# A change to a kernel

A Trainium2 kernel in raw Bass. Each change is traced through the code before it is run; then its result is given, and at the end why.

## The inputs

From the reference program:

~~~python
kernel_name = 'mk_gps_d1_gnn_r8_85a073'
~~~

The reference program's inputs, by name, type and shape:

~~~text
x: float32 [1250, 1024]
src: int32 [41250]
dst: int32 [41250]
L0_gnn_W: float32 [1024, 1024]
L0_gnn_b: float32 [1024]
L0_mix_Wq: float32 [1024, 1024]
L0_mix_bq: float32 [1024]
L0_mix_Wk: float32 [1024, 1024]
L0_mix_bk: float32 [1024]
L0_mix_Wv: float32 [1024, 1024]
L0_mix_bv: float32 [1024]
L0_mix_Wo: float32 [1024, 1024]
L0_mix_bo: float32 [1024]
L0_ffn_w1_w: float32 [512, 1024]
L0_ffn_w1_s: float32 [512]
L0_ffn_w2_w: float32 [512, 1024]
L0_ffn_w2_s: float32 [512]
L0_ffn_h1_w: float32 [512, 512]
L0_ffn_h1_s: float32 [512]
L0_ffn_h2_w: float32 [512, 512]
L0_ffn_h2_s: float32 [512]
L0_ffn_w3_w: float32 [1024, 512]
L0_ffn_w3_s: float32 [1024]
~~~

## The kernel

This version passes the check below. Parts that the changes do not touch are left out, as marked.

~~~python
from contextlib import ExitStack
import concourse.bass as bass
from concourse import mybir
F32 = mybir.dt.float32
F32R = mybir.dt.float32r
BF16 = mybir.dt.bfloat16
F16 = mybir.dt.float16
I32 = mybir.dt.int32
U16 = mybir.dt.uint16
ALU = mybir.AluOpType
ACT = mybir.ActivationFunctionType
AX = mybir.AxisListType
RMAX = bass.bass_isa.ReduceOp.max
P = 128
N = 1250
D = 1024
HID = 512
E = 41250
NT = -(-N // P)
KD = D // P
KH = HID // P
HALF = 512
NCH = -(-E // P)
ROWS_P, ROWS_T = 108, 3
NCH_PAD = 336
STATIC_CHUNKS = 6
EXTRA_CHUNKS = 2
WIN = 16
WCOLS = WIN * NT
NWIN = NT * P // WIN
WPT = P // WIN
CHUNKS = [(0, 418), (418, 416), (834, 416)]
RING = 10
STAGE = 3
EXACT_COUNT = 4096
LN_EPS = 1e-5
DEN_EPS = 1e-6
NEVER = 4095
BIG = 400.0
KV0, Q0, G0, M0, A0, B0, C0, D0, E0 = 0, 32, 48, 64, 72, 80, 88, 92, 96
NSLICE = 104
GATED = [(2 * s + f, c) for s in range(2) for c in range(3) for f in range(2)]
def rows(t):
    return min(P, N - t * P)
# ... lines 45 to 63 left out
UNIT = units()
NBANK = 3
SLAB_END = {KV0 + KD * s + KD - 1: UNIT["kv", s, NT - 1] for s in range(4)}
# ... lines 67 to 70 left out
def windows_of(step):
    if 10 <= step < 40:
        return [2 * (step - 10), 2 * (step - 10) + 1]
    if 40 <= step < 60:
        return [20 + step]
    return []
def tile_ended(step):
    return [w // WPT for w in windows_of(step) if w % WPT == WPT - 1]
def build(nc, x, src_cols, dst_cols, dst_rows, wslices, wo, bkv, bq, gb, bo, scales, w3s, out):
    with ExitStack() as ctx:
        def sb(name, shape, dt, where=ctx):
            return where.enter_context(nc.sbuf_tensor(name, shape, dt))
        def sem(name):
            return ctx.enter_context(nc.semaphore(name))
        PS = ctx.enter_context(nc.psum_tensor("PS", [P, 8, 512], F32))
        act_t = sb("act_t", [P, 2, KD, N], F32R)
# ... lines 87 to 90 left out
        st_blk = sb("st_blk", [P, KD, P], F32)
# ... lines 92 to 98 left out
        cmx = sb("cmx", [P, 16], F32)
        big_i = sb("big_i", [P, 1], I32)
        bounds = sb("bounds", [P, 2 * NWIN], I32)
        wo_sb = sb("wo_sb", [P, 2, 512], F32)
        ph_in = sb("ph_in", [P, 2, N // 2], F32)
        with ExitStack() as r2:
            oh_src = sb("oh_src", [P, 2, STATIC_CHUNKS, P], BF16, r2)
            oh_dst = sb("oh_dst", [P, 2, STATIC_CHUNKS, WCOLS], BF16, r2)
            ex_src = sb("ex_src", [P, EXTRA_CHUNKS, P], BF16, r2)
            ex_dst = sb("ex_dst", [P, EXTRA_CHUNKS, WCOLS], BF16, r2)
            ctile = sb("ctile", [P, 2, P, NT], U16, r2)
            keys = sb("keys", [P, NCH_PAD, 2], F32, r2)
            kcur = sb("kcur", [P, 2, STATIC_CHUNKS, 2], F32, r2)
            kvt = sb("kvt", [P, 2, 512], F32, r2)
# ... lines 113 to 119 left out
            csum = sb("csum", [P, 2, P], F32, r2)
        with ExitStack() as r2:
            hs = sb("hs", [P, 2, NT, 512], F32R, r2)
# ... lines 123 to 145 left out
            rec = sb("rec", [P, 2, 418], F32, r3)
            phiq = sb("phiq", [P, 2, N], F32, r3)
        with ExitStack() as r3:
            ctu = sb("ctu", [P, P, NT], U16, r3)
            cf = sb("cf", [P, 2, NT, P], F32R, r3)
            clo = sb("clo", [P, NT, P], F32R, r3)
            xh = sb("xh", [P, 2, 512], F32, r3)
            gt = sb("gt", [P, 512], F32, r3)
            gb_sb = sb("gb_sb", [P, 2, 512], F32, r3)
# ... lines 155 to 157 left out
        hb = sb("hb", [P, 2, 418], F32)
        w3s_sb = sb("w3s_sb", [P, D], F32)
        phin_d = nc.dram_tensor("phin_d", [KD, P, N], F32, kind="Internal").ap()
        ct_d = nc.dram_tensor("ct_d", [NT, P, P * NT], U16, kind="Internal").ap()
        x1_d = nc.dram_tensor("x1_d", [N, D], F32, kind="Internal").ap()
        x2_d = nc.dram_tensor("x2_d", [N, D], F32, kind="Internal").ap()
        acc_full = sem("acc_full")
# ... lines 165 to 195 left out
        csum_ready = sem("csum_ready")
# ... lines 197 to 212 left out
        big_ready = sem("big_ready")
        hs_hi = sem("hs_hi")
        hs_lo = sem("hs_lo")
        ctu_in = sem("ctu_in")
        cf_ready = sem("cf_ready")
        clo_ready = sem("clo_ready")
        gb_in = sem("gb_in")
        xh_in = [sem(f"xh_in{i}") for i in range(2)]
        x1_ready = sem("x1_ready")
        x1_stored = [sem(f"x1_stored{i}") for i in range(2)]
        wo_in = [sem(f"wo_in{i}") for i in range(2)]
        m_hi = sem("m_hi")
        ph_loaded = [sem(f"ph_loaded{i}") for i in range(2)]
        ph_hi = sem("ph_hi")
        ph_lo = sem("ph_lo")
        xr_in = [sem(f"xr_in{i}") for i in range(2)]
# ... lines 229 to 240 left out
        def bank(i):
            return i % NBANK
        def wait_read(eng, i):
            eng.wait_ge(acc_free[bank(i)], i // NBANK + 1)
        def wait_full(eng, i):
            eng.wait_ge(acc_full, i + 1)
        def slice_ready(k):
            return k + 1 if k < M0 else k + 1 - KD
        def wait_released(eng, k):
            if k in SLAB_END:
                wait_full(eng, SLAB_END[k])
            else:
                eng.wait_ge(w_used, k + 1 - sum(e < k for e in SLAB_END))
        def slot(k):
            return k % RING
        def xrows(d, t):
            return d[t * P:t * P + rows(t), :]
        block = ctx.enter_context(nc.Block())
        @block.sync
        def _(sp):
# ... lines 261 to 275 left out
            def phin_store(f):
                sp.wait_ge(phin_ready, 3 * (f + 1))
                sp.dma_start(phin_d[f], phiq[:, f % 2, :]).then_inc(phin_stored[f % 2], 16)
            stored_tiles = 0
            for step in range(64):
                for dt in (tile_ended(step - 2) if step >= 2 else []):
                    sp.wait_ge(ct_ready, dt + 1)
                    sp.dma_start(ct_d[dt], ctile[:, dt % 2].rearrange("p a b -> p (a b)")).then_inc(ct_stored[dt % 2], 16)
                if step >= 40 and (step - 40) % 3 == 2 and (step - 40) // 3 >= 1:
                    phin_store((step - 40) // 3 - 1)
            phin_store(KD - 1)
            for b in range(2):
                sp.wait_ge(phin_stored[b], 16 * KD // 2)
                sp.wait_ge(ct_stored[b], 16 * NT // 2)
            def ctu_load(i):
                if i >= 1:
                    sp.wait_ge(clo_ready, i)
                sp.dma_start(ctu[:].rearrange("p a b -> p (a b)"), ct_d[i % NT]).then_inc(ctu_in, 16)
            def xh_load(i):
                half, t = divmod(i, NT)
                if i >= 2:
                    sp.wait_ge(x1_stored[i % 2], 16 * (i // 2))
                sp.dma_start(xh[0:rows(t), i % 2, :],
                             x[t * P:t * P + rows(t), half * 512:half * 512 + 512]).then_inc(xh_in[i % 2], 16)
            def gb_load(half):
                if half:
                    sp.wait_ge(x1_ready, NT)
                cols = slice(half * 512, half * 512 + 512)
                sp.dma_start(gb_sb[:, 0, :], gb[:, cols].to_broadcast([P, 512])).then_inc(gb_in, 16)
                sp.dma_start(gb_sb[:, 1, :], bo[:, cols].to_broadcast([P, 512])).then_inc(gb_in, 16)
            def wo_load(i):
                half, p = divmod(i, KD)
                if i >= 2:
                    wait_full(sp, UNIT["m", (i - 2) // KD, (i - 2) % KD])
                sp.dma_start(wo_sb[:, i % 2, :], wo[p, :, half * 512:half * 512 + 512]).then_inc(wo_in[i % 2], 16)
            def ph_load(i):
                if i >= 2:
                    sp.wait_ge(ph_lo, i - 1)
                p, h = divmod(i, 2)
                sp.dma_start(ph_in[:, i % 2, :], phin_d[p, :, h * (N // 2):(h + 1) * (N // 2)]).then_inc(ph_loaded[i % 2], 16)
            ctu_load(0)
            gb_load(0)
            xh_load(0)
            xh_load(1)
            for i in range(2 * NT):
                half, t = divmod(i, NT)
                if i == NT:
                    gb_load(1)
                    for p in range(KD):
                        wo_load(p)
                    ph_load(0)
                    ph_load(1)
                if i + 1 < 2 * NT:
                    ctu_load(i + 1)
                if i >= NT:
                    for j in range(2 * (t + 1), min(2 * (t + 1) + 2, 2 * KD)):
                        ph_load(j)
                sp.wait_ge(x1_ready, i + 1)
                sp.dma_start(x1_d[t * P:t * P + rows(t), half * 512:half * 512 + 512],
# ... lines 335 to 337 left out
            for b in range(2):
                sp.wait_ge(x1_stored[b], 16 * NT)
            sp.dma_start(w3s_sb[:], w3s.to_broadcast([P, D])).then_inc(w3s_in, 16)
            wo_load(KD)
            wo_load(KD + 1)
            def xr_load(i):
                half, t = divmod(i, NT)
                if i >= 2:
                    j = i - 2
                    if j < NT:
                        sp.wait_ge(x2h_stored[j % 2], 16 * (j // 2 + 1))
                    else:
                        sp.wait_ge(x2_stored[j % 2], 16 * ((j - NT) // 2 + 1))
                        sp.wait_ge(xn_ready, NT + j - NT + 1)
                if half == 0:
                    sp.dma_start(xr[0:rows(t), i % 2, 0:512], x1_d[t * P:t * P + rows(t), 0:512]).then_inc(xr_in[i % 2], 16)
                else:
                    sp.wait_ge(x2h_stored[t % 2], 16 * (t // 2 + 1))
                    sp.dma_start(xr[0:rows(t), i % 2, 0:512], x2_d[t * P:t * P + rows(t), 0:512]).then_inc(xr_in[i % 2], 16)
                    sp.dma_start(xr[0:rows(t), i % 2, 512:D], x1_d[t * P:t * P + rows(t), 512:D]).then_inc(xr_in[i % 2], 16)
            xr_load(0)
            xr_load(1)
            for i in range(2 * NT):
                half, t = divmod(i, NT)
                if i == 2:
                    for p in range(2, KD):
                        wo_load(KD + p)
                wait_read(sp, UNIT["mix", half, t])
                cols = slice(half * 512, half * 512 + 512)
# ... lines 367 to 370 left out
            def y_load(t):
                if t >= 2:
                    sp.wait_ge(y_stored[t % 2], 16 * (t // 2))
                sp.dma_start(xr[0:rows(t), t % 2, :], xrows(x2_d, t)).then_inc(y_in[t % 2], 16)
# ... lines 375 to 387 left out
        def _(pool):
            chain = [0]
            def link(ins):
                chain[0] += 1
                ins.then_inc(pool_chain, 1)
                pool.wait_ge(pool_chain, chain[0])
            slices = list(range(M0)) + list(range(A0, NSLICE))
            def load(n):
                pool.dma_start(stage[:, n % STAGE, :], wslices[n]).then_inc(stage_in[n % STAGE], 16)
# ... lines 397 to 401 left out
            def split(n):
                k = slices[n]
                pool.wait_ge(stage_in[n % STAGE], 16 * (n // STAGE + 1))
                if k >= RING:
                    wait_released(pool, k - RING)
                nc.gpsimd.tensor_copy(ring[:, slot(k), 0, :], stage[:, n % STAGE, :]).then_inc(w_hi, 1)
                pool.wait_ge(w_hi, n + 1)
                nc.gpsimd.tensor_tensor(ring[:, slot(k), 1, :], stage[:, n % STAGE, :],
                                        ring[:, slot(k), 0, :].bitcast(F32), ALU.subtract).then_inc(w_ready, 1)
                if n + STAGE < len(slices):
                    pool.wait_ge(w_ready, n + 1)
                    load(n + STAGE)
# ... lines 414 to 422 left out
            nc.gpsimd.iota(thr[:], [[WIN, NWIN]], base=0, channel_multiplier=0,
                           allow_small_or_imprecise_dtypes=True).then_inc(consts, 1)
            pool.wait_ge(score_ready, 1)
            nc.gpsimd.partition_all_reduce(sall[:], smax[:], P, RMAX).then_inc(bounds_max, 1)
# ... lines 427 to 433 left out
        def _(act):
            def ln_root(i):
                act.wait_ge(var_ready, i + 1)
                nc.scalar.activation(ln[0:rows(i % NT), i % 2, 1:2], ln[0:rows(i % NT), i % 2, 0:1],
                                     ACT.Sqrt).then_inc(std_ready, 1)
            def ln_apply(i):
                t = i % NT
                r = rows(t)
                act.wait_ge(rstd_ready, i + 1)
                if i >= 2:
                    act.wait_ge(tr_done, 2 * (i - 1))
                if i < NT:
                    to, of = xn[0:r, i % 2, :], xrow[0:r, i % 2, :]
                else:
                    to, of = xn2[0:r, i % 2, :], xr[0:r, i % 2, :]
                nc.scalar.activation(to, of, ACT.Identity, bias=ln[0:r, i % 2, 5:6],
                                     scale=ln[0:r, i % 2, 4:5]).then_inc(xn_ready, 1)
            def transposed_hi(i):
                t = i % NT
                for g in range(2):
                    act.wait_ge(tr_done, 2 * i + g + 1)
                    nc.scalar.activation(
                        act_t[:, 0, 4 * g:4 * g + 4, t * P:t * P + rows(t)],
                        PS[:, 5 + g, :].rearrange("p (a b) -> p a b", a=4)[:, :, 0:rows(t)],
                        ACT.Copy).then_inc(tr_hi, 1)
            def adj_out(w):
                dt, j = divmod(w, WPT)
                act.wait_ge(adj_done, w + 1)
                if j == 0 and dt >= 2:
                    act.wait_ge(ct_stored[dt % 2], 16 * (dt // 2))
                    act.wait_ge(csum_ready, dt - 1)
                nc.scalar.activation(
                    ctile[:, dt % 2, j * WIN:(j + 1) * WIN, :],
                    PS[:, 5 + w % 2, 0:WCOLS].rearrange("p (a b) -> p a b", a=WIN),
                    ACT.Copy).then_inc(cnt_ready, 1)
            for i in range(2):
                ln_root(i)
# ... lines 471 to 486 left out
            for g in range(2):
                o = slice(64 * g, 64 * g + 64)
                nc.scalar.activation(st_blk[o, :, o], s_ps[o, :, o], ACT.Copy).then_inc(st_ready, 1)
            for i in range(2):
                u = UNIT["z", i]
# ... lines 492 to 495 left out
                nc.scalar.activation(zblk[64:P, 4 * i:4 * i + 4, 64:P], z_ps[64:P, :, 64:P],
                                     ACT.Copy).then_inc(acc_free[bank(u)], 1)
            act.wait_ge(small_in, 32)
            for i in range(24):
# ... lines 500 to 510 left out
            def h_out(half, t):
                u = UNIT["h", half, t]
                wait_full(act, u)
                if half:
                    wait_full(act, UNIT["agg", 0, NT - 1])
                nc.scalar.activation(hs[0:rows(t), 0, t, :], PS[0:rows(t), bank(u), :], ACT.Copy,
                                     scale=dinv[0:rows(t), t:t + 1]).then_inc(hs_hi, 1)
            def cf_out(i):
                act.wait_ge(ctu_in, 16 * (i + 1))
                if i >= 2:
                    wait_full(act, UNIT["agg", (i - 2) // NT, (i - 2) % NT])
                nc.scalar.activation(cf[:, i % 2], ctu[:].rearrange("p a b -> p b a"), ACT.Copy).then_inc(cf_ready, 1)
            act.wait_ge(deg_copied, 1)
            nc.scalar.activation(deg[:, 1, :], deg[:, 0, :], ACT.Sqrt).then_inc(root_deg, 1)
            act.wait_ge(dinv_ready, 1)
            for b in range(2):
                act.wait_ge(ct_stored[b], 16 * NT // 2)
            for t in range(NT):
                h_out(0, t)
            cf_out(0)
            for t in range(NT):
                cf_out(t + 1)
            for t in range(NT):
                h_out(1, t)
            def m_out(half, p):
                u = UNIT["m", half, p]
                wait_full(act, u)
                to = m1[:, 0, p, :] if half else ring[:, slot(M0 + p), 0, :]
                nc.scalar.activation(to, PS[:, bank(u), :], ACT.Copy).then_inc(m_hi, 1)
            wait_full(act, UNIT["h", 1, NT - 1])
            for p in range(KD):
                m_out(0, p)
            def ph_split(i):
                p, h = divmod(i, 2)
                act.wait_ge(ph_loaded[i % 2], 16 * (i // 2 + 1))
                o = slice(h * (N // 2), (h + 1) * (N // 2))
                nc.scalar.activation(act_t[:, 0, p, o], ph_in[:, i % 2, :], ACT.Copy).then_inc(ph_hi, 1)
            for t in range(NT):
                if t + 1 < NT:
                    cf_out(NT + t + 1)
                for i in range(2 * t, min(2 * t + 2, 2 * KD)):
                    ph_split(i)
            wait_full(act, UNIT["agg", 1, NT - 1])
            for p in range(KD):
                m_out(1, p)
            for t in range(NT + 2):
# ... lines 557 to 561 left out
            for i, (f, c) in enumerate(GATED):
# ... lines 563 to 569 left out
                wait_read(act, UNIT["b", f, c])
                nc.scalar.activation(hid_t[:, 0, f, o:o + n], hb[:, i % 2, 0:n], ACT.Copy).then_inc(hid_hi, 1)
            for g in range(2):
                for i in range(12):
# ... lines 574 to 585 left out
                    to = hid_t if g else act_t
                    nc.scalar.activation(to[:, 0, f, o:o + n], hb[:, i % 2, 0:n], ACT.Copy).then_inc(g_hi, 1)
        @block.vector
        def _(dve):
            chain = [0]
            def link(ins):
                chain[0] += 1
                ins.then_inc(dve_chain, 1)
                dve.wait_ge(dve_chain, chain[0])
            def ln_stats(i):
                t = i % NT
                r = rows(t)
                src = (xrow if i < NT else xr)[0:r, i % 2, :]
                for g in range(2):
                    link(dve.bn_stats(stats[0:r, i % 2, 6 * g:6 * g + 6], src[:, 512 * g:512 * g + 512]))
                link(dve.bn_aggr(mv[0:r, i % 2, :], stats[0:r, i % 2, :]))
                dve.tensor_scalar(ln[0:r, i % 2, 0:1], mv[0:r, i % 2, 1:2], LN_EPS, None,
                                  ALU.add).then_inc(var_ready, 1)
            def newton(v, root, y, tmp, tmp2, last):
                link(dve.reciprocal(y, root))
                link(dve.tensor_tensor(tmp, y, y, ALU.mult))
                link(dve.tensor_tensor(tmp2, tmp, v, ALU.mult))
                link(dve.tensor_scalar(tmp, tmp2, -0.5, 1.5, ALU.mult, ALU.add))
                return dve.tensor_tensor(last, y, tmp, ALU.mult)
            def ln_finish(i):
                r = rows(i % NT)
                c = [ln[0:r, i % 2, j:j + 1] for j in range(6)]
                dve.wait_ge(std_ready, i + 1)
                dve.wait_ge(var_ready, i + 1)
                link(newton(c[0], c[1], c[2], c[3], c[5], c[4]))
                dve.scalar_tensor_tensor(c[5], mv[0:r, i % 2, 0:1], -1.0, c[4], ALU.mult, ALU.mult).then_inc(rstd_ready, 1)
            def transposed_lo(i):
                t = i % NT
                for g in range(2):
                    dve.wait_ge(tr_hi, 2 * i + g + 1)
                    o = slice(t * P, t * P + rows(t))
                    dve.tensor_tensor(act_t[:, 1, 4 * g:4 * g + 4, o],
                                      PS[:, 5 + g, :].rearrange("p (a b) -> p a b", a=4)[:, :, 0:rows(t)],
                                      act_t[:, 0, 4 * g:4 * g + 4, o].bitcast(F32), ALU.subtract).then_inc(tr_lo, 1)
            def edge_list():
# ... lines 626 to 638 left out
                for t in range(ROWS_T):
# ... lines 640 to 643 left out
                    link(dve.tensor_scalar(lo, lo, d_id[a, 1, t:t + 1], None, ALU.mult))
                dve.tensor_reduce(smax[a].rearrange("p (a b) -> p a b", a=2), score[a], AX.X, ALU.max).then_inc(score_ready, 1)
            def edge_bounds():
                dve.wait_ge(bounds_max, 1)
                link(dve.tensor_scalar(smax[:, 0:NWIN], sall[:, 0:NWIN], -1.0, BIG, ALU.mult, ALU.add))
                link(dve.tensor_scalar(smax[:, 0:NWIN], smax[:, 0:NWIN], float(NCH), None, ALU.min))
                link(dve.tensor_copy(bounds[:, 0:NWIN], smax[:, 0:NWIN]))
                dve.tensor_copy(bounds[:, NWIN:], sall[:, NWIN:]).then_inc(bounds_ready, 1)
            def first_chunk(w):
                return dve.value_load(bounds[0:1, w:w + 1], min_val=0, max_val=NCH)
            def end_chunk(w):
                return dve.value_load(bounds[0:1, NWIN + w:NWIN + w + 1], min_val=0, max_val=NCH + 1)
# ... lines 656 to 678 left out
                        dve.wait_ge(ex_used, dve.snap(trips))
            def count_tile(dt):
                dve.wait_ge(cnt_ready, WPT * (dt + 1))
                c = ctile[:, dt % 2, :, dt]
                dve.tensor_tensor(c, c, ident_u[:], ALU.add).then_inc(ct_ready, 1)
                dve.wait_ge(ct_ready, dt + 1)
                if dt >= 2:
                    dve.wait_ge(deg_done, dt - 1)
                dve.tensor_reduce(csum[:, dt % 2, :], ctile[:, dt % 2], AX.X, ALU.add).then_inc(csum_ready, 1)
                dve.wait_ge(csum_ready, dt + 1)
                link(dve.tensor_reduce(cmx[:, dt:dt + 1], csum[:, dt % 2, :], AX.X, ALU.max))
            for i in range(2):
# ... lines 691 to 695 left out
            for step in range(40):
# ... lines 697 to 712 left out
                if step >= 2:
                    dve.wait_ge(s_done, step - 1)
                dve.tensor_tensor(kvt[0:r, b, :], PS[0:r, bank(u), :], kvb[0:r, s % 2, :], ALU.add).then_inc(acc_free[bank(u)], 1)
                wait_read(dve, u)
                dve.tensor_scalar(kmin[0:r, b, :], kvt[0:r, b, 0:256], 0.0, None, ALU.min).then_inc(kmin_ready, 1)
                dve.wait_ge(kexp_ready, step + 1)
                dve.scalar_tensor_tensor(phik[0:r, b, :], kvt[0:r, b, 0:256], 0.0, kexp[0:r, b, :],
                                         ALU.max, ALU.add).then_inc(phik_ready, 1)
                dve.wait_ge(phik_ready, step + 1)
                z = ksum[0:r, 256 * s:256 * s + 256]
                if t == 0:
                    dve.tensor_copy(z, phik[0:r, b, :]).then_inc(ksum_ready, 1)
                else:
                    dve.tensor_tensor(z, z, phik[0:r, b, :], ALU.add).then_inc(ksum_ready, 1)
                if step == 10:
                    dve.wait_ge(bounds_ready, 1)
# ... lines 729 to 736 left out
            def q_out(i):
# ... lines 738 to 741 left out
                dve.tensor_scalar(qmin[:, i % 2, 0:n], PS[:, bank(u), 0:n], bq_sb[:, f:f + 1], 0.0,
                                  ALU.add, ALU.min).then_inc(qmin_ready, 1)
                dve.wait_ge(qact_ready, i + 1)
                wait_read(dve, u)
                if f >= 2 and c == 0:
                    dve.wait_ge(phin_stored[f % 2], 16 * (f // 2))
                dve.tensor_tensor(phiq[:, f % 2, o:o + n], qexp[:, i % 2, 0:n], qrel[:, i % 2, 0:n],
                                  ALU.add).then_inc(phiq_ready, 1)
            def den_out(i):
                f, c = divmod(i, 3)
                o, n = CHUNKS[c]
                dve.wait_ge(den_done, i + 1)
                dve.tensor_scalar(rec[:, i % 2, 0:n], PS[:, 3 + i % 2, 0:n], DEN_EPS, None, ALU.add).then_inc(den_read, 1)
                dve.wait_ge(den_read, i + 1)
                link(dve.reciprocal(rec[:, i % 2, 0:n], rec[:, i % 2, 0:n]))
                dve.tensor_tensor(phiq[:, f % 2, o:o + n], phiq[:, f % 2, o:o + n], rec[:, i % 2, 0:n],
                                  ALU.mult).then_inc(phin_ready, 1)
# ... lines 759 to 778 left out
            def h_lo(half, t):
                r = rows(t)
                u = UNIT["h", half, t]
                dve.wait_ge(hs_hi, NT * half + t + 1)
                dve.scalar_tensor_tensor(hs[0:r, 1, t, :], PS[0:r, bank(u), :], dinv[0:r, t:t + 1],
                                         hs[0:r, 0, t, :].bitcast(F32), ALU.mult, ALU.subtract).then_inc(acc_free[bank(u)], 1)
            def c_lo(i):
                dve.wait_ge(cf_ready, i + 1)
                if i >= 1:
                    wait_full(dve, UNIT["agg", (i - 1) // NT, (i - 1) % NT])
                dve.tensor_tensor(clo[:], ctu[:].rearrange("p a b -> p b a"), cf[:, i % 2].bitcast(F32),
                                  ALU.subtract).then_inc(clo_ready, 1)
            def agg_out(i):
                half, t = divmod(i, NT)
                r = rows(t)
                u = UNIT["agg", half, t]
                wait_full(dve, u)
                dve.wait_ge(gb_in, 32 * (half + 1))
                dve.wait_ge(xh_in[i % 2], 16 * (i // 2 + 1))
                a = xh[0:r, i % 2, :]
                dve.scalar_tensor_tensor(gt[0:r, :], PS[0:r, bank(u), :], dinv[0:r, t:t + 1], gb_sb[0:r, 0, :],
                                         ALU.mult, ALU.add).then_inc(acc_free[bank(u)], 1)
                wait_read(dve, u)
                link(dve.scalar_tensor_tensor(a, gt[0:r, :], 0.0, a, ALU.max, ALU.add))
                dve.tensor_tensor(a, a, gb_sb[0:r, 1, :], ALU.add).then_inc(x1_ready, 1)
            for t in range(NT):
                h_lo(0, t)
                if t < 3:
                    den_out(21 + t)
            c_lo(0)
            for t in range(NT):
                agg_out(t)
                c_lo(t + 1)
            for t in range(NT):
                h_lo(1, t)
            def m_lo(half, p):
                u = UNIT["m", half, p]
                dve.wait_ge(m_hi, KD * half + p + 1)
                if half:
                    to, hi = m1[:, 1, p, :], m1[:, 0, p, :]
                else:
                    to, hi = ring[:, slot(M0 + p), 1, :], ring[:, slot(M0 + p), 0, :]
                dve.tensor_tensor(to, PS[:, bank(u), :], hi.bitcast(F32), ALU.subtract).then_inc(acc_free[bank(u)], 1)
            for p in range(KD):
                m_lo(0, p)
            for t in range(NT):
                for i in range(2 * t, min(2 * t + 2, 2 * KD)):
                    p, h = divmod(i, 2)
                    o = slice(h * (N // 2), (h + 1) * (N // 2))
                    dve.wait_ge(ph_hi, i + 1)
                    dve.tensor_tensor(act_t[:, 1, p, o], ph_in[:, i % 2, :], act_t[:, 0, p, o].bitcast(F32),
                                      ALU.subtract).then_inc(ph_lo, 1)
                agg_out(NT + t)
                if t + 1 < NT:
                    c_lo(NT + t + 1)
            def mix_out(i):
                half, t = divmod(i, NT)
                r = rows(t)
                u = UNIT["mix", half, t]
                wait_full(dve, u)
                if half:
                    dve.wait_ge(xr_in[i % 2], 16 * (NT // 2) + 32 * ((i - NT) // 2 + 1))
                else:
                    dve.wait_ge(xr_in[i % 2], 16 * (i // 2 + 1))
                a = xr[0:r, i % 2, 512 * half:512 * half + 512]
                dve.tensor_tensor(a, PS[0:r, bank(u), :], a, ALU.add).then_inc(acc_free[bank(u)], 1)
                wait_read(dve, u)
            for t in range(NT):
# ... lines 847 to 857 left out
            for i, (f, c) in enumerate(GATED):
# ... lines 859 to 865 left out
                dve.tensor_tensor(hid_t[:, 1, f, o:o + n], hb[:, i % 2, 0:n], hid_t[:, 0, f, o:o + n].bitcast(F32),
                                  ALU.subtract).then_inc(hid_lo, 1)
            for j in range(24):
                g, i = divmod(j, 12)
# ... lines 870 to 888 left out
        def _(pe):
            def open_unit(u):
                if u >= NBANK:
                    pe.wait_ge(acc_free[bank(u)], u // NBANK)
                return bank(u)
# ... lines 894 to 906 left out
            def node_rows(hl, k, t):
                return act_t[:, hl, k, t * P:t * P + rows(t)]
            def gemm_rows(u, t, k0, first, last):
                b = open_unit(u)
                out_ap = PS[0:rows(t), b, :]
                for k in range(KD):
                    if first:
                        pe.wait_ge(w_ready, slice_ready(k0 + k))
                    pe.matmul(out_ap, node_rows(0, k, t), ring[:, slot(k0 + k), 0, :], start=(k == 0), stop=False)
                    pe.matmul(out_ap, node_rows(1, k, t), ring[:, slot(k0 + k), 0, :], start=False, stop=False)
                    ins = pe.matmul(out_ap, node_rows(0, k, t), ring[:, slot(k0 + k), 1, :], start=False, stop=(k == KD - 1))
                    if last and k < KD - 1:
                        ins.then_inc(w_used, 1)
                ins.then_inc(acc_full, 1)
            def kv_sum(step):
                s, t = divmod(step, NT)
                r = rows(t)
                pe.wait_ge(phik_ready, step + 1)
                for p in range(2):
                    o = 256 * (s % 2) + P * p
                    ins = pe.matmul(PS[:, 3 + s // 2, o:o + P], kvt[0:r, step % 2, 256 + P * p:256 + P * (p + 1)],
                                    phik[0:r, step % 2, P * p:P * (p + 1)], start=(t == 0 and p == 0),
                                    stop=(t == NT - 1), skip_group_check=True)
                ins.then_inc(s_done, 1)
# ... lines 931 to 953 left out
            def degree(dt):
                pe.wait_ge(csum_ready, dt + 1)
                pe.matmul(PS[0:rows(dt), 7, dt:dt + 1], csum[:, dt % 2, 0:rows(dt)], ones[:, 0:1],
                          start=True, stop=True).then_inc(deg_done, 1)
            def around(step):
                for w in (windows_of(step - 1) if step >= 1 else []):
                    window(w)
                for dt in (tile_ended(step - 3) if step >= 3 else []):
                    degree(dt)
# ... lines 963 to 986 left out
            def gemm_cols(u, f, c, k0, nk, x_t, first, last):
# ... lines 988 to 990 left out
                for k in range(nk):
# ... lines 992 to 997 left out
                    if last and k < nk - 1:
                        ins.then_inc(w_used, 1)
                ins.then_inc(acc_full, 1)
            def denominator(i):
                f, c = divmod(i, 3)
                o, n = CHUNKS[c]
                for j in range(2):
                    wait_read(pe, UNIT["z", j])
                pe.wait_ge(st_ready, 2)
                pe.wait_ge(phiq_ready, i + 1)
                if i >= 2:
                    pe.wait_ge(den_read, i - 1)
                pe.matmul(PS[:, 3 + i % 2, 0:n], zblk[:, f, :], phiq[:, f % 2, o:o + n],
                          start=True, stop=True).then_inc(den_done, 1)
            for i in range(24):
                f, c = divmod(i, 3)
# ... lines 1014 to 1019 left out
            for half in range(2):
# ... lines 1021 to 1025 left out
                if half:
                    for p in range(KD):
                        u = UNIT["m", 0, p]
                        b = open_unit(u)
                        pe.wait_ge(st_ready, 2)
                        pe.wait_ge(wo_in[p % 2], 16 * (p // 2 + 1))
                        pe.matmul(PS[:, b, :], st_blk[:, p, :], wo_sb[:, p % 2, :], start=True, stop=True).then_inc(acc_full, 1)
                else:
                    pe.wait_ge(big_ready, 1)
                    pe_big = pe.value_load(big_i[0:1, 0:1], min_val=0, max_val=2 * E)
                for t in range(NT):
# ... lines 1037 to 1039 left out
                    out_ap = PS[0:rows(t), b, :]
                    pe.wait_ge(cf_ready, i + 1)
                    if t == 0:
                        for j in range(NT):
                            wait_read(pe, UNIT["h", half, j])
                    for st in range(NT):
                        lhs = cf[0:rows(st), i % 2, st, 0:rows(t)]
                        pe.matmul(out_ap, lhs, hs[0:rows(st), 0, st, :], start=(st == 0), stop=False)
                        if st < NT - 1:
                            pe.matmul(out_ap, lhs, hs[0:rows(st), 1, st, :], start=False, stop=False)
                    with pe.If(pe_big > EXACT_COUNT):
                        pe.wait_ge(clo_ready, i + 1)
                        for st in range(NT):
                            for hl in range(2):
                                pe.matmul(out_ap, clo[0:rows(st), st, 0:rows(t)], hs[0:rows(st), hl, st, :],
                                          start=False, stop=False)
                    st = NT - 1
                    pe.matmul(out_ap, cf[0:rows(st), i % 2, st, 0:rows(t)], hs[0:rows(st), 1, st, :],
                              start=False, stop=True).then_inc(acc_full, 1)
            def mix(half, t):
                u = UNIT["mix", half, t]
                b = open_unit(u)
                out_ap = PS[0:rows(t), b, :]
                for k in range(KD):
                    m = [m1[:, hl, k, :] if half else ring[:, slot(M0 + k), hl, :] for hl in range(2)]
                    pe.matmul(out_ap, node_rows(0, k, t), m[0], start=(k == 0), stop=False)
                    pe.matmul(out_ap, node_rows(1, k, t), m[0], start=False, stop=False)
                    ins = pe.matmul(out_ap, node_rows(0, k, t), m[1], start=False, stop=(k == KD - 1))
                    if half == 0 and t == NT - 1 and k < KD - 1:
                        ins.then_inc(w_used, 1)
                ins.then_inc(acc_full, 1)
            pe.wait_ge(ph_lo, 2 * KD)
            for p in range(KD):
                wait_read(pe, UNIT["m", 0, p])
            for t in range(NT):
                if t == 2:
                    for p in range(KD):
                        u = UNIT["m", 1, p]
                        b = open_unit(u)
                        pe.wait_ge(wo_in[p % 2], 16 * ((KD + p) // 2 + 1))
                        pe.matmul(PS[:, b, :], st_blk[:, p, :], wo_sb[:, p % 2, :], start=True, stop=True).then_inc(acc_full, 1)
                mix(0, t)
            for p in range(KD):
                wait_read(pe, UNIT["m", 1, p])
# ... lines 1084 to 1103 left out
            for t in range(NT):
                for h in range(2):
# ... lines 1106 to 1108 left out
                    for k in range(KH):
# ... lines 1110 to 1115 left out
                        ins = pe.matmul(out_ap, lhs[0], ring[:, s, 1, :], start=False, stop=(k == KH - 1))
                    ins.then_inc(acc_full, 1)
_OUT = ((N, D), "float32")
def kernel(**inputs):
# ... lines 1120 to 1123 left out
    wk, wv, wq, wo = (g[f"L0_mix_W{c}"].T for c in "kvqo")
# ... lines 1125 to 1147 left out
        "scales": np.stack([g[f"L0_ffn_{n}_s"].reshape(KH, P).T for n in ("w1", "w2", "h1", "h2")], 1),
        "w3s": g["L0_ffn_w3_s"].reshape(1, D),
    }
    nc = _bacc.Bacc("TRN2", target_bir_lowering=False, num_devices=1)
    arrays, args = {}, []
    for name, v in a.items():
        v = np.ascontiguousarray(v)
        arrays[f"in_{name}_dram"] = v
        args.append(nc.dram_tensor(f"in_{name}_dram", v.shape, mybir.dt.from_np(v.dtype), kind="ExternalInput").ap())
    args.append(nc.dram_tensor("out_0_dram", _OUT[0], F32, kind="ExternalOutput").ap())
# ... lines 1158 to 1161 left out
~~~

## The check

Each version is built for the chip and then run in the instruction-level simulator with its race detector on. The run must end, and the outputs must be finite and agree with the reference within bounds. A version can fail by a data race, a semaphore race, a deadlock, NaN or inf, wrong values, a read of memory that it has not written, or a refusal by the build. The simulator fills memory that was never written with NaN and refuses most reads of bytes that still belong to an earlier tile.

## Change 1, to the kernel above

~~~diff
--- before.py
+++ after.py
@@ -32,6 +32,8 @@
 CHUNKS = [(0, 418), (418, 416), (834, 416)]
 RING = 10
 STAGE = 3
+WO_BUFS = 6
+PH_BUFS = 3
 EXACT_COUNT = 4096
 LN_EPS = 1e-5
 DEN_EPS = 1e-6
@@ -99,8 +101,8 @@
         cmx = sb("cmx", [P, 16], F32)
         big_i = sb("big_i", [P, 1], I32)
         bounds = sb("bounds", [P, 2 * NWIN], I32)
-        wo_sb = sb("wo_sb", [P, 2, 512], F32)
-        ph_in = sb("ph_in", [P, 2, N // 2], F32)
+        wo_sb = sb("wo_sb", [P, WO_BUFS, 512], F32)
+        ph_in = sb("ph_in", [P, PH_BUFS, 418], F32)
         with ExitStack() as r2:
             oh_src = sb("oh_src", [P, 2, STATIC_CHUNKS, P], BF16, r2)
             oh_dst = sb("oh_dst", [P, 2, STATIC_CHUNKS, WCOLS], BF16, r2)
@@ -146,9 +148,10 @@
             rec = sb("rec", [P, 2, 418], F32, r3)
             phiq = sb("phiq", [P, 2, N], F32, r3)
         with ExitStack() as r3:
-            ctu = sb("ctu", [P, P, NT], U16, r3)
-            cf = sb("cf", [P, 2, NT, P], F32R, r3)
-            clo = sb("clo", [P, NT, P], F32R, r3)
+            cf = sb("cf", [P, 2, NT, P], F32, r3)
+        with ExitStack() as r3:
+            cf_r = sb("cf_r", [P, 2, NT, P], F32R, r3)
+            ctu = sb("ctu", [P, 2, P, NT], U16, r3)
             xh = sb("xh", [P, 2, 512], F32, r3)
             gt = sb("gt", [P, 512], F32, r3)
             gb_sb = sb("gb_sb", [P, 2, 512], F32, r3)
@@ -213,16 +216,15 @@
         big_ready = sem("big_ready")
         hs_hi = sem("hs_hi")
         hs_lo = sem("hs_lo")
-        ctu_in = sem("ctu_in")
+        ctu_in = [sem(f"ctu_in{i}") for i in range(2)]
         cf_ready = sem("cf_ready")
-        clo_ready = sem("clo_ready")
         gb_in = sem("gb_in")
         xh_in = [sem(f"xh_in{i}") for i in range(2)]
         x1_ready = sem("x1_ready")
         x1_stored = [sem(f"x1_stored{i}") for i in range(2)]
-        wo_in = [sem(f"wo_in{i}") for i in range(2)]
+        wo_in = [sem(f"wo_in{i}") for i in range(WO_BUFS)]
         m_hi = sem("m_hi")
-        ph_loaded = [sem(f"ph_loaded{i}") for i in range(2)]
+        ph_loaded = [sem(f"ph_loaded{i}") for i in range(PH_BUFS)]
         ph_hi = sem("ph_hi")
         ph_lo = sem("ph_lo")
         xr_in = [sem(f"xr_in{i}") for i in range(2)]
@@ -288,9 +290,9 @@
                 sp.wait_ge(phin_stored[b], 16 * KD // 2)
                 sp.wait_ge(ct_stored[b], 16 * NT // 2)
             def ctu_load(i):
-                if i >= 1:
-                    sp.wait_ge(clo_ready, i)
-                sp.dma_start(ctu[:].rearrange("p a b -> p (a b)"), ct_d[i % NT]).then_inc(ctu_in, 16)
+                if i >= 2:
+                    sp.wait_ge(cf_ready, i - 1)
+                sp.dma_start(ctu[:, i % 2].rearrange("p a b -> p (a b)"), ct_d[i % NT]).then_inc(ctu_in[i % 2], 16)
             def xh_load(i):
                 half, t = divmod(i, NT)
                 if i >= 2:
@@ -305,30 +307,34 @@
                 sp.dma_start(gb_sb[:, 1, :], bo[:, cols].to_broadcast([P, 512])).then_inc(gb_in, 16)
             def wo_load(i):
                 half, p = divmod(i, KD)
-                if i >= 2:
-                    wait_full(sp, UNIT["m", (i - 2) // KD, (i - 2) % KD])
-                sp.dma_start(wo_sb[:, i % 2, :], wo[p, :, half * 512:half * 512 + 512]).then_inc(wo_in[i % 2], 16)
+                if i >= WO_BUFS:
+                    wait_full(sp, UNIT["m", (i - WO_BUFS) // KD, (i - WO_BUFS) % KD])
+                sp.dma_start(wo_sb[:, i % WO_BUFS, :], wo[p, :, half * 512:half * 512 + 512]).then_inc(wo_in[i % WO_BUFS], 16)
             def ph_load(i):
-                if i >= 2:
-                    sp.wait_ge(ph_lo, i - 1)
-                p, h = divmod(i, 2)
-                sp.dma_start(ph_in[:, i % 2, :], phin_d[p, :, h * (N // 2):(h + 1) * (N // 2)]).then_inc(ph_loaded[i % 2], 16)
+                if i >= PH_BUFS:
+                    sp.wait_ge(ph_lo, i - PH_BUFS + 1)
+                f, c = divmod(i, 3)
+                o, n = CHUNKS[c]
+                sp.dma_start(ph_in[:, i % PH_BUFS, 0:n], phin_d[f, :, o:o + n]).then_inc(ph_loaded[i % PH_BUFS], 16)
             ctu_load(0)
+            ctu_load(1)
             gb_load(0)
             xh_load(0)
             xh_load(1)
+            for p in range(WO_BUFS):
+                wo_load(p)
             for i in range(2 * NT):
                 half, t = divmod(i, NT)
                 if i == NT:
                     gb_load(1)
-                    for p in range(KD):
+                    for p in range(WO_BUFS, KD + WO_BUFS):
                         wo_load(p)
-                    ph_load(0)
-                    ph_load(1)
-                if i + 1 < 2 * NT:
-                    ctu_load(i + 1)
+                    for j in range(3):
+                        ph_load(j)
+                if i + 2 < 2 * NT:
+                    ctu_load(i + 2)
                 if i >= NT:
-                    for j in range(2 * (t + 1), min(2 * (t + 1) + 2, 2 * KD)):
+                    for j in range(3 * (t + 1), min(3 * (t + 1) + 3, 3 * KD)):
                         ph_load(j)
                 sp.wait_ge(x1_ready, i + 1)
                 sp.dma_start(x1_d[t * P:t * P + rows(t), half * 512:half * 512 + 512],
@@ -338,8 +344,6 @@
             for b in range(2):
                 sp.wait_ge(x1_stored[b], 16 * NT)
             sp.dma_start(w3s_sb[:], w3s.to_broadcast([P, D])).then_inc(w3s_in, 16)
-            wo_load(KD)
-            wo_load(KD + 1)
             def xr_load(i):
                 half, t = divmod(i, NT)
                 if i >= 2:
@@ -360,7 +364,7 @@
             for i in range(2 * NT):
                 half, t = divmod(i, NT)
                 if i == 2:
-                    for p in range(2, KD):
+                    for p in range(WO_BUFS, KD):
                         wo_load(KD + p)
                 wait_read(sp, UNIT["mix", half, t])
                 cols = slice(half * 512, half * 512 + 512)
@@ -516,10 +520,10 @@
                 nc.scalar.activation(hs[0:rows(t), 0, t, :], PS[0:rows(t), bank(u), :], ACT.Copy,
                                      scale=dinv[0:rows(t), t:t + 1]).then_inc(hs_hi, 1)
             def cf_out(i):
-                act.wait_ge(ctu_in, 16 * (i + 1))
+                act.wait_ge(ctu_in[i % 2], 16 * (i // 2 + 1))
                 if i >= 2:
                     wait_full(act, UNIT["agg", (i - 2) // NT, (i - 2) % NT])
-                nc.scalar.activation(cf[:, i % 2], ctu[:].rearrange("p a b -> p b a"), ACT.Copy).then_inc(cf_ready, 1)
+                nc.scalar.activation(cf[:, i % 2], ctu[:, i % 2].rearrange("p a b -> p b a"), ACT.Copy).then_inc(cf_ready, 1)
             act.wait_ge(deg_copied, 1)
             nc.scalar.activation(deg[:, 1, :], deg[:, 0, :], ACT.Sqrt).then_inc(root_deg, 1)
             act.wait_ge(dinv_ready, 1)
@@ -527,11 +531,14 @@
                 act.wait_ge(ct_stored[b], 16 * NT // 2)
             for t in range(NT):
                 h_out(0, t)
-            cf_out(0)
-            for t in range(NT):
-                cf_out(t + 1)
+                if t in (6, 8):
+                    cf_out((t - 6) // 2)
+            for t in range(NT - 1):
+                cf_out(t + 2)
             for t in range(NT):
                 h_out(1, t)
+                if t == 2:
+                    cf_out(NT + 1)
             def m_out(half, p):
                 u = UNIT["m", half, p]
                 wait_full(act, u)
@@ -541,15 +548,15 @@
             for p in range(KD):
                 m_out(0, p)
             def ph_split(i):
-                p, h = divmod(i, 2)
-                act.wait_ge(ph_loaded[i % 2], 16 * (i // 2 + 1))
-                o = slice(h * (N // 2), (h + 1) * (N // 2))
-                nc.scalar.activation(act_t[:, 0, p, o], ph_in[:, i % 2, :], ACT.Copy).then_inc(ph_hi, 1)
+                f, c = divmod(i, 3)
+                o, n = CHUNKS[c]
+                act.wait_ge(ph_loaded[i % PH_BUFS], 16 * (i // PH_BUFS + 1))
+                nc.scalar.activation(act_t[:, 0, f, o:o + n], ph_in[:, i % PH_BUFS, 0:n], ACT.Copy).then_inc(ph_hi, 1)
             for t in range(NT):
-                if t + 1 < NT:
-                    cf_out(NT + t + 1)
-                for i in range(2 * t, min(2 * t + 2, 2 * KD)):
+                for i in range(3 * t, min(3 * t + 3, 3 * KD)):
                     ph_split(i)
+                if t + 2 < NT:
+                    cf_out(NT + t + 2)
             wait_full(act, UNIT["agg", 1, NT - 1])
             for p in range(KD):
                 m_out(1, p)
@@ -782,12 +789,6 @@
                 dve.wait_ge(hs_hi, NT * half + t + 1)
                 dve.scalar_tensor_tensor(hs[0:r, 1, t, :], PS[0:r, bank(u), :], dinv[0:r, t:t + 1],
                                          hs[0:r, 0, t, :].bitcast(F32), ALU.mult, ALU.subtract).then_inc(acc_free[bank(u)], 1)
-            def c_lo(i):
-                dve.wait_ge(cf_ready, i + 1)
-                if i >= 1:
-                    wait_full(dve, UNIT["agg", (i - 1) // NT, (i - 1) % NT])
-                dve.tensor_tensor(clo[:], ctu[:].rearrange("p a b -> p b a"), cf[:, i % 2].bitcast(F32),
-                                  ALU.subtract).then_inc(clo_ready, 1)
             def agg_out(i):
                 half, t = divmod(i, NT)
                 r = rows(t)
@@ -805,10 +806,8 @@
                 h_lo(0, t)
                 if t < 3:
                     den_out(21 + t)
-            c_lo(0)
             for t in range(NT):
                 agg_out(t)
-                c_lo(t + 1)
             for t in range(NT):
                 h_lo(1, t)
             def m_lo(half, p):
@@ -822,15 +821,13 @@
             for p in range(KD):
                 m_lo(0, p)
             for t in range(NT):
-                for i in range(2 * t, min(2 * t + 2, 2 * KD)):
-                    p, h = divmod(i, 2)
-                    o = slice(h * (N // 2), (h + 1) * (N // 2))
+                for i in range(3 * t, min(3 * t + 3, 3 * KD)):
+                    f, c = divmod(i, 3)
+                    o, n = CHUNKS[c]
                     dve.wait_ge(ph_hi, i + 1)
-                    dve.tensor_tensor(act_t[:, 1, p, o], ph_in[:, i % 2, :], act_t[:, 0, p, o].bitcast(F32),
-                                      ALU.subtract).then_inc(ph_lo, 1)
+                    dve.tensor_tensor(act_t[:, 1, f, o:o + n], ph_in[:, i % PH_BUFS, 0:n],
+                                      act_t[:, 0, f, o:o + n].bitcast(F32), ALU.subtract).then_inc(ph_lo, 1)
                 agg_out(NT + t)
-                if t + 1 < NT:
-                    c_lo(NT + t + 1)
             def mix_out(i):
                 half, t = divmod(i, NT)
                 r = rows(t)
@@ -1028,8 +1025,8 @@
                         u = UNIT["m", 0, p]
                         b = open_unit(u)
                         pe.wait_ge(st_ready, 2)
-                        pe.wait_ge(wo_in[p % 2], 16 * (p // 2 + 1))
-                        pe.matmul(PS[:, b, :], st_blk[:, p, :], wo_sb[:, p % 2, :], start=True, stop=True).then_inc(acc_full, 1)
+                        pe.wait_ge(wo_in[p % WO_BUFS], 16 * (p // WO_BUFS + 1))
+                        pe.matmul(PS[:, b, :], st_blk[:, p, :], wo_sb[:, p % WO_BUFS, :], start=True, stop=True).then_inc(acc_full, 1)
                 else:
                     pe.wait_ge(big_ready, 1)
                     pe_big = pe.value_load(big_i[0:1, 0:1], min_val=0, max_val=2 * E)
@@ -1043,18 +1040,18 @@
                         for j in range(NT):
                             wait_read(pe, UNIT["h", half, j])
                     for st in range(NT):
-                        lhs = cf[0:rows(st), i % 2, st, 0:rows(t)]
+                        lhs = cf_r[0:rows(st), i % 2, st, 0:rows(t)]
                         pe.matmul(out_ap, lhs, hs[0:rows(st), 0, st, :], start=(st == 0), stop=False)
                         if st < NT - 1:
                             pe.matmul(out_ap, lhs, hs[0:rows(st), 1, st, :], start=False, stop=False)
                     with pe.If(pe_big > EXACT_COUNT):
-                        pe.wait_ge(clo_ready, i + 1)
                         for st in range(NT):
-                            for hl in range(2):
-                                pe.matmul(out_ap, clo[0:rows(st), st, 0:rows(t)], hs[0:rows(st), hl, st, :],
-                                          start=False, stop=False)
+                            lhs = cf[0:rows(st), i % 2, st, 0:rows(t)]
+                            pe.matmul(out_ap, lhs, hs[0:rows(st), 0, st, :].bitcast(F32), start=(st == 0), stop=False)
+                            if st < NT - 1:
+                                pe.matmul(out_ap, lhs, hs[0:rows(st), 1, st, :].bitcast(F32), start=False, stop=False)
                     st = NT - 1
-                    pe.matmul(out_ap, cf[0:rows(st), i % 2, st, 0:rows(t)], hs[0:rows(st), 1, st, :],
+                    pe.matmul(out_ap, cf_r[0:rows(st), i % 2, st, 0:rows(t)], hs[0:rows(st), 1, st, :],
                               start=False, stop=True).then_inc(acc_full, 1)
             def mix(half, t):
                 u = UNIT["mix", half, t]
@@ -1076,8 +1073,9 @@
                     for p in range(KD):
                         u = UNIT["m", 1, p]
                         b = open_unit(u)
-                        pe.wait_ge(wo_in[p % 2], 16 * ((KD + p) // 2 + 1))
-                        pe.matmul(PS[:, b, :], st_blk[:, p, :], wo_sb[:, p % 2, :], start=True, stop=True).then_inc(acc_full, 1)
+                        i = KD + p
+                        pe.wait_ge(wo_in[i % WO_BUFS], 16 * (i // WO_BUFS + 1))
+                        pe.matmul(PS[:, b, :], st_blk[:, p, :], wo_sb[:, i % WO_BUFS, :], start=True, stop=True).then_inc(acc_full, 1)
                 mix(0, t)
             for p in range(KD):
                 wait_read(pe, UNIT["m", 1, p])
@@ -1148,7 +1146,7 @@
         "scales": np.stack([g[f"L0_ffn_{n}_s"].reshape(KH, P).T for n in ("w1", "w2", "h1", "h2")], 1),
         "w3s": g["L0_ffn_w3_s"].reshape(1, D),
     }
-    nc = _bacc.Bacc("TRN2", target_bir_lowering=False, num_devices=1)
+    nc = _bacc.Bacc("TRN2", target_bir_lowering=False, num_devices=1, dynamic_dma_scratch_size=8192)
     arrays, args = {}, []
     for name, v in a.items():
         v = np.ascontiguousarray(v)
~~~

### Trace

1. Hunks in order.
 - Constants `WO_BUFS = 6` and `PH_BUFS = 3` are new. `wo_sb` goes from 2 to 6 slots, and `ph_in` from 2x625 to 3x418.
 - `cf` becomes F32 in its own ExitStack. `cf_r` (F32R, same shape) opens the next one, `ctu` gets 2 slots, and `clo` is gone.
 - `ctu_in`, `wo_in` and `ph_loaded` become lists per slot. `clo_ready` is gone.
 - SP: `ctu_load`, `wo_load`, `ph_load` and their call sites change.
 - ACT: `cf_out` calls move and `ph_split` works on CHUNKS.
 - DVE: `c_lo` is removed and the ph_lo loop works on CHUNKS.
 - PE: `wo_in` indices change, aggregation reads `cf_r`, and the big branch uses F32 matmuls.
 - Builder: `dynamic_dma_scratch_size=8192`.

2. Space. `wo_sb` grows by 4*2048 = 8192 B and `ph_in` from 5000 to 5016 B. The scratch argument asks for 8192 B, against the 16 KiB carveout the Trainium skill gives (SBUF), so the outer level nets +16 B. The inner region went from 2560+10240+5120 = 17920 B to 10240+5120 = 15360 B, 2560 B less. Other tensors are left out, so the total cannot be formed. Nothing printed shows an overflow.

3. Who writes `cf_r`? `cf_out` writes `cf[:, i % 2]`, and PE reads `cf_r[0:rows(st), i % 2, st, ...]`. `cf` is the only tensor in its stack, which closes before `cf_r` opens from the same base. Both are 2*10*128*4 = 10240 B, with equal slot strides of 5120 B. The bytes read are therefore those that ACT wrote, although under the other name. The order is `pe.wait_ge(cf_ready, i + 1)`. Written-byte tracking by address sees fresh bytes; a check by tensor name would object. This remains the main uncertainty. The values are integer counts, and `EXACT_COUNT` gates the range in which F32R is taken as exact, so an unrounded F32 write loses nothing there.

4. Does `cf` at the region base overrun live earlier data? It overlaps the first `r3` tensors. `cf_out(0)` now runs after `h_out(0, 6)` and waits `ctu_in[0]` >= 16. SP issues that load only after waiting all `phin_stored` and `ct_stored`, so `phiq` and `rec` are finished with. The same waits precede `ctu_load(1)`, `gb_load` and `xh_load`.

5. Can the early `cf_out(0)` hang? The last phin stores need `den_out(23)`, which follows `h_lo(0, 2)` and needs only `h_out` 0..2. ACT has issued 0..6 by then. PE can open `h(0, 9)` with unit 6 read. The place of denominators 21..23 on PE is left out (lines 1014 to 1025); no cycle shows in the printed lines.

6. `ctu` slots. Load 2 waits `cf_ready` >= 1, which is `cf_out(0)`, the reader of slot 0. Load 11 is issued in SP trip 9 after `cf_ready` >= 10. Load 19 (trip 17) waits 18. `cf_out(11)` waits `ctu_in[1]` >= 96, the sixth load of slot 1 (1,3,5,7,9,11). Each slot has one load in flight, because the reader of i-2 waited on it.

7. `cf_out` order. Calls 0 and 1 come at t=6 and 8, then 2..10, then 11 after `h_out(1, 2)`, then 12..19. That makes twenty in order. Number 11 waits for `agg(0, 9)`, the last reader of slot 1, which `h_out(1, 0)` already waited for.

8. Does SP stall in trip 10? It waits `x1_ready` >= 10, then calls `wo_load` 6..13, which wait for m(0,0)..m(0,7). Those need wo 0..5 (preloaded) and 6, 7, which wait only for m(0,0) and m(0,1). ACT reaches `m_out(0, p)` after `cf_out(11)`, whose load was issued in trip 9. `cf_out(12)` comes only after the m units. No cycle.

9. `wo` counts. p=7 waits `wo_in[1]` >= 32, from loads 1 and 7. For half 1, i=8 waits `wo_in[2]` >= 32 and i=15 waits `wo_in[3]` >= 48 (3, 9, 15). Loads 14 and 15 follow at SP trip 2 of the mix loop and wait for m(1,0) and m(1,1), whose inputs 8 and 9 are already loaded. SP trips 0 and 1 wait for mix(0,0) and mix(0,1), which PE issues before the m units. Closed.

10. `ph` path. SP loads 0..2 and then 3(t+1).. up to 23. Load 3 waits `ph_lo` >= 1, load 23 waits 21. ACT and DVE both take 3t..3t+2 for t = 0..7, 24 in all. Widths 418, 416 and 416 fit the slot, and the chunks cover 1250 columns. `act_t` is overwritten only after ACT waited for `h(1, NT-1)`. DVE waits `ph_hi`, so `ph_lo` also covers the ACT read of the slot. In SP trip 10, load 5 waits `ph_lo` >= 3, which splits 0..2 supply without needing any later load.

11. The consumer still says `pe.wait_ge(ph_lo, 2 * KD)`, that is 16, while the total is now 24. Are ops 16..23 ordered before the mix? The hi halves are: `cf_out(19)` follows `ph_split` 21..23 on ACT, and agg(1,9) waits `cf_ready` >= 20. For the lo halves, PE program order puts agg(1,7), agg(1,8), agg(1,9) before mix(0,0). `open_unit` of mix(0,0) then waits for the read of the unit three back, agg(1,7). That increment is in `agg_out(17)`, which DVE issues after ph ops 21..23. The Trainium skill calls VectorE strict FIFO, with a pipeline flush after each op (VectorE page), and the count waits on `ph_lo` itself lean on completion order. The short count is covered through `acc_free`. The contents of `units` are left out, but the bank counting fits this order only. A detector that denied in-order completion on DVE would report a data race here.

12. Big branch. The F32 matmuls restart with `start=(st == 0)`, which overwrites the open sum, and the final F32R lo matmul closes it. The operands are F32 on both sides: `cf` is allocated F32, and `hs` is read through `.bitcast(F32)`. The restart inside an open group happens only when the branch is taken; the final lo term with a rounded count is small. `clo_ready` and all its waits left together: SP waits `cf_ready` instead.

13. Smaller scratch. Pool's loads are `stage` slices of 512 columns over 128 partitions, and with `STAGE = 3` at most three are in flight. The Trainium skill gives 8 data pairs plus completion per engine for a 128-partition transfer, a modest number against 8192 B per partition.

14. Weighing. The riskiest new access is the PE read of `cf_r` over bytes written as `cf`. It is closed by equal base, shape and stride and by `pe.wait_ge(cf_ready, i + 1)`. Next is the stale `2 * KD`, closed by `open_unit` through `agg_out(17)`. If one of these fails, it would be a refused read (G) or a data race (B). No certain fault was found, so the forecast is a pass, with real doubt on those two.

Verdict before the run: it passes the check (chance of passing: 62 in 100).

### Result

The version read memory that it had not written, or went out of bounds.

~~~text
RuntimeError: Attempt to read data for sbuf tensor cf_r (id: 64) accessed memory that's potentially conflicting with
  - cf (line 84, 
~~~

## Why change 1 failed

Another version passed the same check. Against the failing version (the hunks that bear on the fault; 12 others are left out):

~~~diff
--- before.py
+++ after.py
@@ -148,10 +148,9 @@
             rec = sb("rec", [P, 2, 418], F32, r3)
             phiq = sb("phiq", [P, 2, N], F32, r3)
         with ExitStack() as r3:
-            cf = sb("cf", [P, 2, NT, P], F32, r3)
-        with ExitStack() as r3:
-            cf_r = sb("cf_r", [P, 2, NT, P], F32R, r3)
-            ctu = sb("ctu", [P, 2, P, NT], U16, r3)
+            ctu = sb("ctu", [P, 2, NT, P], U16, r3)
+            cf = sb("cf", [P, 2, NT, P], F32R, r3)
+            clo = sb("clo", [P, NT, P], F32R, r3)
             xh = sb("xh", [P, 2, 512], F32, r3)
             gt = sb("gt", [P, 512], F32, r3)
             gb_sb = sb("gb_sb", [P, 2, 512], F32, r3)
@@ -1040,18 +1050,18 @@
                         for j in range(NT):
                             wait_read(pe, UNIT["h", half, j])
                     for st in range(NT):
-                        lhs = cf_r[0:rows(st), i % 2, st, 0:rows(t)]
+                        lhs = cf[0:rows(st), i % 2, st, 0:rows(t)]
                         pe.matmul(out_ap, lhs, hs[0:rows(st), 0, st, :], start=(st == 0), stop=False)
                         if st < NT - 1:
                             pe.matmul(out_ap, lhs, hs[0:rows(st), 1, st, :], start=False, stop=False)
                     with pe.If(pe_big > EXACT_COUNT):
+                        pe.wait_ge(clo_ready, i + 1)
                         for st in range(NT):
-                            lhs = cf[0:rows(st), i % 2, st, 0:rows(t)]
-                            pe.matmul(out_ap, lhs, hs[0:rows(st), 0, st, :].bitcast(F32), start=(st == 0), stop=False)
-                            if st < NT - 1:
-                                pe.matmul(out_ap, lhs, hs[0:rows(st), 1, st, :].bitcast(F32), start=False, stop=False)
+                            for hl in range(2):
+                                pe.matmul(out_ap, clo[0:rows(st), st, 0:rows(t)], hs[0:rows(st), hl, st, :],
+                                          start=False, stop=False)
                     st = NT - 1
-                    pe.matmul(out_ap, cf_r[0:rows(st), i % 2, st, 0:rows(t)], hs[0:rows(st), 1, st, :],
+                    pe.matmul(out_ap, cf[0:rows(st), i % 2, st, 0:rows(t)], hs[0:rows(st), 1, st, :],
                               start=False, stop=True).then_inc(acc_full, 1)
             def mix(half, t):
                 u = UNIT["mix", half, t]
~~~

The printed code writes `cf_r` nowhere. `cf_out` writes `cf[:, i % 2]`, and PE reads `lhs = cf_r[0:rows(st), i % 2, st, 0:rows(t)]`. `cf` is allocated alone in an `ExitStack` that closes. `cf_r`, with the same shape and 10240 B per partition, opens the next one and reuses that space. ACT's later write still goes through the handle `cf`. So at the first aggregation matmul, likely i = 0, the read through `cf_r` meets bytes recorded as `cf`'s. The message names that pair. `pe.wait_ge(cf_ready, i + 1)` orders the events but does not change the owner. The rule comes from the stated check, which refuses most reads of bytes belonging to an earlier tile, and from the message.

The repair allocates one `cf` in F32R, beside `ctu` and `clo`, and makes both PE reads use `cf`. Writer and reader then share one tensor, which removes the alias. The exact branch goes back to `clo`, because `cf` is no longer kept in F32. The new `ctu` layout does not bear on this.

On a chip the refusal itself has no counterpart. With equal base and strides, which the two stacks suggest, PE would read the bytes that ACT had finished writing. How F32R treats unrounded F32 words beyond small counts is not settled by the Trainium skill. Not run.

The trace in hindsight. Step 3 found the exact access and then discounted it: "Written-byte tracking by address sees fresh bytes; a check by tensor name would object." It assumed that fresh bytes were enough. The stated check says more: most reads of bytes that still belong to an earlier tile are refused. The trace had itself noted that ACT wrote "under the other name", and a search for `cf_r` in the change finds an allocation and PE reads, but no write. That fails on every schedule, at the first aggregation, so step 14 should not have called it closed by "equal base, shape and stride" and `pe.wait_ge(cf_ready, i + 1)`. A semaphore gives order, not ownership.

Step 1 has a small slip: only `ctu_in` becomes a list. `wo_in` and `ph_loaded` were already lists of two and only grow. The other counts hold on recount: 17920 B against 15360 B, and ctu, wo and ph waits. No printed hunk of the repair touches the short `pe.wait_ge(ph_lo, 2 * KD)` of step 11, but 12 hunks are left out, so whether the passing version keeps it is not shown. In change 1 its cover through `acc_free` and `agg_out(17)` rests on VectorE completing in order, and this run does not test it.

To carry over. When a change allocates two names over the same SBUF bytes in successive scopes to view them as two dtypes, look for a write through the name that is read; under this checker, for most reads, bytes written through the other name do not count, whatever semaphore orders them.
